# A change to a kernel

A Trainium2 kernel in raw Bass. Each change is traced through the code before it is run; then its result is given, and at the end why.

## The inputs

The reference program's inputs, by name, type and shape:

~~~text
x: float32 [1, 128, 256]
ctx_1024: float32 [1, 12544, 256]
L0_attn_w_attn: float32 [256, 768]
L0_attn_b_attn: float32 [768]
L0_attn_w_proj: float32 [256, 256]
L0_attn_b_proj: float32 [256]
L0_ffn_W: float32 [256, 256]
L0_ffn_b: float32 [256]
L0_ffn_V_r: float32 [256, 32]
L0_ffn_C: float32 [256, 32]
~~~

## The kernel

This version passes the check below.

~~~python
from contextlib import ExitStack
import concourse.bass as bass
from concourse import mybir
F32 = mybir.dt.float32
F32R = mybir.dt.float32r
BF16 = mybir.dt.bfloat16
ALU = mybir.AluOpType
ACT = mybir.ActivationFunctionType
AX_X = mybir.AxisListType.X
P = 128
NHEAD = 16
EPS = 1e-5
MASKED = -1e30
STEP = 4
SLOTS = 8
RING = STEP * SLOTS
LAG = 3
SPLITS = 5
PROBS = 4
ENDING = 2
def perceiver_kernel(nc, x, ctx_rows, ctx_cols, w_qk, b_qk, w_v, b_v, w_proj, b_proj,
                     w_ffn, b_ffn, v_r, c_t, out):
    T, D = x.shape
    DC = D // P
    TILES = ctx_rows.shape[1] // D
    STEPS = -(-TILES // STEP)
    HD = D // NHEAD
    GROUPS = 4
    HM = NHEAD // GROUPS
    def head_of(j, m):
        return (m // 2) * (NHEAD // DC) + 2 * j + m % 2
    R = v_r.shape[0]
    SCALE = float(HD) ** -0.5
    assert T == P
    def tiles_of(s):
        return min(STEP, TILES - s * STEP)
    with ExitStack() as ctx:
        def sb(name, shape, dt=F32):
            return ctx.enter_context(nc.sbuf_tensor(name, shape, dt))
        def psum(name, shape):
            return ctx.enter_context(nc.psum_tensor(name, shape, F32))
        def sem(name):
            return ctx.enter_context(nc.semaphore(name))
        x0 = sb("x0", [P, D])
        x1 = sb("x1", [P, D])
        x1_bias = sb("x1_bias", [P, D])
        x2_bias = sb("x2_bias", [P, D])
        x3 = sb("x3", [P, D])
        centred = sb("centred", [P, D])
        rstd_diag = sb("rstd_diag", [P, P])
        normed_t = sb("normed_t", [P, DC, P])
        query_t = sb("query_t", [P, DC, P])
        bn = sb("bn", [P, 9])
        mean_var = sb("mean_var", [P, 2])
        minus_half = sb("minus_half", [P, 1])
        rstd = sb("rstd", [P, 1])
        rows_ring = sb("rows_ring", [P, RING, D])
        cols_ring = sb("cols_ring", [P, RING, DC, P])
        neg_max = sb("neg_max", [P, 2, STEP])
        sums = sb("sums", [P, 2, STEP])
        inv_sums = sb("inv_sums", [P, 2, STEP])
        probs = sb("probs", [P, PROBS, 2, STEP, P], F32R)
        rows_split = sb("rows_split", [P, SPLITS, STEP, 2, D], F32R)
        ident = sb("ident", [P, P])
        ident_bf = sb("ident_bf", [P, P], BF16)
        mask = sb("mask", [P, P], BF16)
        warm = sb("warm", [P, P], BF16)
        in_head = sb("in_head", [P, P // HD])
        parity = sb("parity", [P, 2])
        wqk_sb = sb("wqk_sb", [P, DC, 2 * DC, P])
        bqk_sb = sb("bqk_sb", [P, 2 * DC])
        wv_sb = sb("wv_sb", [P, DC, D])
        bv_sb = sb("bv_sb", [P, D])
        wproj_sb = sb("wproj_sb", [P, DC, D])
        bproj_sb = sb("bproj_sb", [P, D])
        wffn_sb = sb("wffn_sb", [P, DC, D])
        bffn_sb = sb("bffn_sb", [P, D])
        vr_sb = sb("vr_sb", [R, DC, P])
        ct_sb = sb("ct_sb", [R, D])
        q_t = sb("q_t", [P, DC, P])
        k_t = sb("k_t", [P, DC, 2, P])
        bq_scaled = sb("bq_scaled", [P, DC])
        v_pad = sb("v_pad", [P, DC, 2, HM, 32])
        head_max = sb("head_max", [P, GROUPS, HM])
        shifted = sb("shifted", [P, HM, P])
        head_exp = sb("head_exp", [P, GROUPS, HM, P])
        head_exp_t = sb("head_exp_t", [P, GROUPS, HM, P])
        head_sums = sb("head_sums", [P, DC, 2, HM])
        head_inv = sb("head_inv", [P, DC, 2, HM])
        head_inv_wide = sb("head_inv_wide", [P, DC, HM, 2, HD])
        inv_t = sb("inv_t", [P, DC, P])
        y_t = sb("y_t", [P, DC, P])
        proj_sums = sb("proj_sums", [P, DC])
        proj_means = sb("proj_means", [P, DC])
        wproj_centred = sb("wproj_centred", [P, DC, D])
        x1_bias_sum = sb("x1_bias_sum", [P, 1])
        x1_bias_mean = sb("x1_bias_mean", [P, 1])
        x1_bias_centred = sb("x1_bias_centred", [P, D])
        spent = sb("spent", [P, D])
        x2_centred_t = sb("x2_centred_t", [P, DC, P])
        bank = [psum(f"bank{i}", [P, 512]) for i in range(8)]
        scores = [bank[0], bank[1], bank[6], bank[7], bank[5]]
        weighted, weighted_end = bank[2], bank[6]
        turn = [bank[5], bank[6]]
        head_scores = [bank[0], bank[1], bank[3], bank[4]]
        low_rank_ps = bank[7]
        k_ps, q_ps, v_ps = [bank[2], bank[6]], [bank[5], bank[7]], bank[2]
        exp_t_ps = [bank[5], bank[6], bank[7], bank[5]]
        inv_ps = [bank[6], bank[7]]
        y_t_ps = [bank[3], bank[4]]
        x2_ps, x2_t_ps, ffn_ps = bank[0], [bank[1], bank[2]], bank[6]
        x_landed = sem("x_landed")
        warm_ready = sem("warm_ready")
        rows_landed = [sem(f"rows_landed{i}") for i in range(SLOTS)]
        cols_landed = [sem(f"cols_landed{i}") for i in range(SLOTS)]
        weights_landed = sem("weights_landed")
        consts_ready = sem("consts_ready")
        pads_ready = sem("pads_ready")
        bq_scaled_ready = sem("bq_scaled_ready")
        pool_step = sem("pool_step")
        dve_step = sem("dve_step")
        eps_ready = sem("eps_ready")
        stats_ready = sem("stats_ready")
        rstd_ready = sem("rstd_ready")
        centred_ready = sem("centred_ready")
        rstd_diag_ready = sem("rstd_diag_ready")
        turned = sem("turned")
        turn_copied = sem("turn_copied")
        turn_copied_first = sem("turn_copied_first")
        scores_ready = sem("scores_ready")
        max_ready = sem("max_ready")
        exps_ready = sem("exps_ready")
        inverted = sem("inverted")
        probs_high = sem("probs_high")
        probs_ready = sem("probs_ready")
        rows_high = sem("rows_high")
        rows_ready = sem("rows_ready")
        summed = sem("summed")
        x1_ready = sem("x1_ready")
        x1_bias_ready = sem("x1_bias_ready")
        x2_ready = sem("x2_ready")
        x2_bias_ready = sem("x2_bias_ready")
        q_ready = sem("q_ready")
        k_ready = sem("k_ready")
        v_ready = sem("v_ready")
        q_copied = sem("q_copied")
        k_copied = sem("k_copied")
        parity_ready = sem("parity_ready")
        v_copied = sem("v_copied")
        head_scores_ready = sem("head_scores_ready")
        head_max_ready = sem("head_max_ready")
        shifted_ready = sem("shifted_ready")
        head_exp_ready = sem("head_exp_ready")
        exp_turned = sem("exp_turned")
        exp_t_copied = [sem(f"exp_t_copied{j}") for j in range(GROUPS)]
        y_summed = sem("y_summed")
        head_inv_ready = sem("head_inv_ready")
        inv_spread = sem("inv_spread")
        inv_copied = sem("inv_copied")
        y_t_ready = sem("y_t_ready")
        low_rank_ready = sem("low_rank_ready")
        wffn_ready = sem("wffn_ready")
        act_step = sem("act_step")
        x1_bias_centred_ready = sem("x1_bias_centred_ready")
        wproj_centred_ready = sem("wproj_centred_ready")
        x2_t_ready = sem("x2_t_ready")
        x2_t_copied = sem("x2_t_copied")
        ffn_ready = sem("ffn_ready")
        x3_ready = sem("x3_ready")
        out_stored = sem("out_stored")
        weights = [(wqk_sb, w_qk), (bqk_sb, b_qk), (wv_sb, w_v), (bv_sb, b_v.to_broadcast([P, D])),
                   (wproj_sb, w_proj), (bproj_sb, b_proj.to_broadcast([P, D])), (wffn_sb, w_ffn), (bffn_sb, b_ffn.to_broadcast([P, D])),
                   (vr_sb, v_r), (ct_sb, c_t)]
        NCONSTS = 5
        WARM_START, WARM_X, WARM_QUERY, WARM_EXPS, WARM_TURNS = 4, 3, 1, 5, (2, 2)
        block = ctx.enter_context(nc.Block())
        @block.sync
        def _(sp):
            sp.dma_start(x0[:], x).then_inc(x_landed, 16)
            def load_cols(s):
                slot, n = s % SLOTS, tiles_of(s)
                if s >= SLOTS:
                    sp.wait_ge(scores_ready, s - SLOTS + 1)
                sp.dma_start(cols_ring[:, slot * STEP:slot * STEP + n].rearrange("p t c e -> p (t c e)"),
                             ctx_cols[:, s * STEP * D:(s * STEP + n) * D]).then_inc(cols_landed[slot], 16)
            def load_rows(s):
                slot, n = s % SLOTS, tiles_of(s)
                if s >= SLOTS:
                    sp.wait_ge(rows_ready, s - SLOTS + 1)
                sp.dma_start(rows_ring[:, slot * STEP:slot * STEP + n].rearrange("p t d -> p (t d)"),
                             ctx_rows[:, s * STEP * D:(s * STEP + n) * D]).then_inc(rows_landed[slot], 16)
            load_cols(0)
            load_cols(1)
            load_rows(0)
            for s in range(2, STEPS):
                load_cols(s)
                load_rows(s - 1)
            load_rows(STEPS - 1)
            for dst, src in weights:
                sp.dma_start(dst[:], src).then_inc(weights_landed, 16)
            sp.wait_ge(x3_ready, 1)
            sp.dma_start(out, x3[:]).then_inc(out_stored, 16)
            sp.wait_ge(out_stored, 16)
        @block.gpsimd
        def _(pool):
            pool.memset(ident[:], 0.0).then_inc(pool_step, 1)
            pool.memset(ident_bf[:], 0.0).then_inc(pool_step, 1)
            pool.memset(mask[:], 0.0).then_inc(pool_step, 1)
            pool.memset(in_head[:], 1.0).then_inc(pool_step, 1)
            pool.memset(minus_half[:], -0.5).then_inc(consts_ready, 1)
            pool.wait_ge(pool_step, 4)
            pool.affine_select(out=ident[:], in_=ident[:], compare_op=ALU.not_equal, fill=1.0, base=0,
                               pattern=[[-1, P]], channel_multiplier=1).then_inc(consts_ready, 1)
            pool.affine_select(out=ident_bf[:], in_=ident_bf[:], compare_op=ALU.not_equal, fill=1.0, base=0,
                               pattern=[[-1, P]], channel_multiplier=1).then_inc(consts_ready, 1)
            pool.affine_select(out=mask[:], in_=mask[:], compare_op=ALU.is_ge, fill=MASKED, base=0,
                               pattern=[[-1, P]], channel_multiplier=1).then_inc(consts_ready, 1)
            pool.affine_select(out=in_head[:], in_=in_head[:], compare_op=ALU.is_ge, fill=0.0, base=0,
                               pattern=[[-HD, P // HD]], channel_multiplier=1).then_inc(pool_step, 1)
            pool.wait_ge(pool_step, 5)
            pool.affine_select(out=in_head[:], in_=in_head[:], compare_op=ALU.is_ge, fill=0.0, base=HD - 1,
                               pattern=[[HD, P // HD]], channel_multiplier=-1).then_inc(consts_ready, 1)
            pool.wait_ge(consts_ready, NCONSTS)
            def inverse_std(n):
                pool.wait_ge(stats_ready, n + 1)
                pool.tensor_tensor(rstd[:], mean_var[:, 1:2], minus_half[:], ALU.pow).then_inc(rstd_ready, 1)
            inverse_std(0)
            pool.memset(v_pad[:], 0.0).then_inc(pads_ready, 1)
            for s in range(STEPS):
                n, slot, b = tiles_of(s), s % SLOTS, s % SPLITS
                pool.wait_ge(rows_high, s + 1)
                pool.tensor_tensor(rows_split[:, b, 0:n, 1, :], rows_ring[:, slot * STEP:slot * STEP + n, :],
                                   rows_split[:, b, 0:n, 0, :].bitcast(F32), ALU.subtract).then_inc(rows_ready, 1)
            pool.wait_ge(weights_landed, 16 * len(weights))
            pool.tensor_scalar(bq_scaled[:], bqk_sb[:, 0:DC], SCALE, None, ALU.mult).then_inc(bq_scaled_ready, 1)
            inverse_std(1)
            inverse_std(2)
        @block.tensor
        def _(pe):
            def turn_normed(n):
                pe.wait_ge(centred_ready, n + 1)
                pe.wait_ge(rstd_diag_ready, n + 1)
                for c in range(DC):
                    pe.matmul(turn[c][:, 0:P], centred[:, c * P:(c + 1) * P], rstd_diag[:],
                              start=True, stop=True).then_inc(turned, 1)
            def score(s):
                n, slot = tiles_of(s), s % SLOTS
                into = scores[s % len(scores)]
                pe.wait_ge(cols_landed[slot], 16 * (s // SLOTS + 1))
                if s >= len(scores):
                    pe.wait_ge(probs_ready, s - len(scores) + 1)
                for t in range(n):
                    for c in range(DC):
                        if s == 0 and t == 0 and c == 1:
                            pe.wait_ge(turn_copied, 1)
                        last = pe.matmul(into[:, t * P:(t + 1) * P], cols_ring[:, slot * STEP + t, c, :],
                                         query_t[:, c, :], start=(c == 0), stop=(c == DC - 1))
                last.then_inc(scores_ready, 1)
            def weigh(s):
                n, b, pb = tiles_of(s), s % SPLITS, s % PROBS
                pe.wait_ge(rows_ready, s + 1)
                pe.wait_ge(probs_ready, s + 1)
                for t in range(n):
                    if s < STEPS - ENDING:
                        pe.matmul(weighted[:], probs[:, pb, 0, t, :],
                                  rows_split[:, b, t].rearrange("p i d -> p (i d)"),
                                  start=(s == 0 and t == 0), stop=False, skip_group_check=True)
                        last = pe.matmul(weighted[:, 0:D], probs[:, pb, 1, t, :], rows_split[:, b, t, 0, :],
                                         start=False, stop=(s == STEPS - ENDING - 1 and t == n - 1),
                                         skip_group_check=True)
                    else:
                        for i in range(2):
                            pe.matmul(weighted_end[:, 0:D], probs[:, pb, 0, t, :], rows_split[:, b, t, i, :],
                                      start=(s == STEPS - ENDING and t == 0 and i == 0), stop=False,
                                      skip_group_check=True)
                        last = pe.matmul(weighted_end[:, 0:D], probs[:, pb, 1, t, :], rows_split[:, b, t, 0, :],
                                         start=False, stop=(s == STEPS - 1 and t == n - 1), skip_group_check=True)
                last.then_inc(summed, 1)
            def keep_warm(count, into=turn[0][:]):
                for _ in range(count):
                    pe.matmul(into, warm[:], warm[:].unsqueeze(1).to_broadcast([P, 4, P]), start=True, stop=True)
            def mask_scores(j):
                pe.matmul(head_scores[j][:], ident_bf[:], mask[:].unsqueeze(1).to_broadcast([P, HM, P]),
                          start=True, stop=False, skip_group_check=True)
            pe.wait_ge(warm_ready, 1)
            keep_warm(WARM_START)
            pe.wait_ge(consts_ready, NCONSTS)
            mask_scores(2)
            mask_scores(3)
            keep_warm(WARM_X)
            turn_normed(0)
            keep_warm(WARM_QUERY, scores[1][:])
            pe.wait_ge(turn_copied_first, 1)
            for s in range(STEPS + LAG):
                if s < STEPS:
                    score(s)
                if s >= LAG:
                    weigh(s - LAG)
            pe.wait_ge(probs_ready, STEPS)
            mask_scores(0)
            pe.wait_ge(weights_landed, 16 * len(weights))
            for c in range(DC):
                pe.matmul(low_rank_ps[:, c * D:(c + 1) * D], vr_sb[:, c, :], ct_sb[:], start=(c == 0), stop=False,
                          skip_group_check=True)
            for c in range(DC):
                last = pe.matmul(low_rank_ps[:, c * D:(c + 1) * D], ident[:], wffn_sb[:, c, :], start=False,
                                 stop=(c == DC - 1), skip_group_check=True)
            last.then_inc(low_rank_ready, 1)
            pe.wait_ge(x1_ready, 1)
            turn_normed(1)
            mask_scores(1)
            pe.wait_ge(turn_copied_first, 2)
            for n in [DC, 0, DC + 1, 1]:
                if n == 1:
                    pe.wait_ge(wffn_ready, 1)
                ps = q_ps[n][:, 0:P] if n < DC else k_ps[n - DC][:, 0:P]
                for c in range(DC):
                    if n == DC and c == 1:
                        pe.wait_ge(turn_copied, 2)
                    last = pe.matmul(ps, wqk_sb[:, c, n, :], normed_t[:, c, :], start=(c == 0), stop=(c == DC - 1))
                last.then_inc(q_ready if n < DC else k_ready, 1)
            def values(c):
                return pe.matmul(v_ps[:, 0:D], normed_t[:, c, :], wv_sb[:, c, :], start=(c == 0),
                                 stop=(c == DC - 1), skip_group_check=True)
            for m in range(HM):
                pe.wait_ge(k_copied, m // 2 + 1)
                pe.wait_ge(q_copied, m // 2 + 1)
                for j in range(GROUPS):
                    rows = slice(32 * j, 32 * j + 32)
                    last = pe.matmul(head_scores[j][:, m * P:(m + 1) * P], q_t[rows, m // 2, :],
                                     k_t[rows, m // 2, m % 2, :], start=False, stop=True, skip_group_check=True)
                    if m == HM - 1:
                        last.then_inc(head_scores_ready, 1)
            values(0)
            values(1).then_inc(v_ready, 1)
            keep_warm(WARM_EXPS, exp_t_ps[0][:])
            def turn_exps(j):
                pe.wait_ge(head_exp_ready, j + 1)
                for m in range(HM):
                    last = pe.transpose(exp_t_ps[j][:, m * P:(m + 1) * P], head_exp[:, j, m, :], ident[:])
                last.then_inc(exp_turned, 1)
            def weigh_values(j):
                c, e = j // 2, j % 2
                pe.wait_ge(exp_t_copied[j], 1)
                for m in range(HM):
                    last = pe.matmul(y_t_ps[c][32 * m:32 * m + 32, 0:P], v_pad[:, c, e, m, :],
                                     head_exp_t[:, j, m, :], start=(e == 0), stop=(e == 1), skip_group_check=True)
                last.then_inc(y_summed, 1)
            def spread_inverse(c):
                pe.wait_ge(head_inv_ready, c + 1)
                pe.matmul(inv_ps[c][:, 0:P], head_inv_wide[:, c].rearrange("p m e d -> p (m e d)"), ident[:],
                          start=True, stop=True).then_inc(inv_spread, 1)
            turn_exps(0)
            keep_warm(WARM_TURNS[0], exp_t_ps[1][:])
            turn_exps(1)
            pe.matmul(x2_ps[:, 0:D], ident[:], x1_bias[:], start=True, stop=False, skip_group_check=True)
            pe.wait_ge(x1_bias_centred_ready, 1)
            pe.wait_ge(v_copied, 2)
            for c in range(DC):
                pe.matmul(x2_t_ps[c][:, 0:P], x1_bias_centred[:, c * P:(c + 1) * P], ident[:], start=True, stop=False,
                          skip_group_check=True)
            turn_exps(2)
            weigh_values(0)
            keep_warm(WARM_TURNS[1], exp_t_ps[3][:])
            turn_exps(3)
            weigh_values(1)
            spread_inverse(0)
            weigh_values(2)
            spread_inverse(1)
            weigh_values(3)
            pe.wait_ge(wproj_centred_ready, 1)
            def project_turned(c, i):
                return pe.matmul(x2_t_ps[c][:, 0:P], wproj_centred[:, i, c * P:(c + 1) * P], y_t[:, i, :],
                                 start=False, stop=(i == DC - 1), skip_group_check=True)
            def project(i):
                return pe.matmul(x2_ps[:, 0:D], y_t[:, i, :], wproj_sb[:, i, :], start=False,
                                 stop=(i == DC - 1), skip_group_check=True)
            pe.wait_ge(y_t_ready, 1)
            project(0)
            project_turned(0, 0)
            project_turned(1, 0)
            pe.wait_ge(y_t_ready, 2)
            project_turned(0, 1).then_inc(x2_t_ready, 1)
            project(1).then_inc(x2_ready, 1)
            project_turned(1, 1).then_inc(x2_t_ready, 1)
            for c in range(DC):
                pe.wait_ge(x2_t_copied, c + 1)
                last = pe.matmul(ffn_ps[:, 0:D], x2_centred_t[:, c, :], wffn_sb[:, c, :], start=(c == 0),
                                 stop=(c == DC - 1))
            last.then_inc(ffn_ready, 1)
        @block.scalar
        def _(act):
            def copy_turn(n, dst):
                act.wait_ge(turned, DC * n + 1)
                act.copy(dst[:, 0, :], turn[0][:, 0:P]).then_inc(turn_copied_first, 1)
            def split_rows(s):
                n, slot, b = tiles_of(s), s % SLOTS, s % SPLITS
                act.wait_ge(rows_landed[slot], 16 * (s // SLOTS + 1))
                if s >= SPLITS:
                    act.wait_ge(summed, s - SPLITS + 1)
                act.copy(rows_split[:, b, 0:n, 0, :], rows_ring[:, slot * STEP:slot * STEP + n, :])\
                   .then_inc(rows_high, 1)
            def exponents(s):
                n, b, on = tiles_of(s), s % 2, scores[s % len(scores)]
                act.wait_ge(max_ready, s + 1)
                if s >= 2:
                    act.wait_ge(inverted, s - 1)
                for t in range(n):
                    last = act.activation(on[:, t * P:(t + 1) * P], on[:, t * P:(t + 1) * P], ACT.Exp,
                                          bias=neg_max[:, b, t:t + 1], accum_out=sums[:, b, t:t + 1])
                last.then_inc(exps_ready, 1)
            copy_turn(0, query_t)
            for s in range(STEPS):
                split_rows(s)
                exponents(s)
            act.wait_ge(weights_landed, 16 * len(weights))
            act_links = [0]
            def act_link(ins):
                act_links[0] += 1
                ins.then_inc(act_step, 1)
                act.wait_ge(act_step, act_links[0])
            for c in range(DC):
                act_link(act.activation(spent[:], wproj_sb[:, c, :], ACT.Identity, accum_out=proj_sums[:, c:c + 1]))
            act_link(act.mul(proj_means[:], proj_sums[:], -1.0 / D))
            for c in range(DC):
                last = act.activation(wproj_centred[:, c, :], wproj_sb[:, c, :], ACT.Identity,
                                      bias=proj_means[:, c:c + 1])
            last.then_inc(wproj_centred_ready, 1)
            copy_turn(1, normed_t)
            act.wait_ge(low_rank_ready, 1)
            act.copy(wffn_sb[:].rearrange("p c o -> p (c o)"), low_rank_ps[:]).then_inc(wffn_ready, 1)
            act.wait_ge(x1_bias_ready, 1)
            act_link(act.activation(spent[:], x1_bias[:], ACT.Identity, accum_out=x1_bias_sum[:]))
            act_link(act.mul(x1_bias_mean[:], x1_bias_sum[:], -1.0 / D))
            act.activation(x1_bias_centred[:], x1_bias[:], ACT.Identity, bias=x1_bias_mean[:])\
               .then_inc(x1_bias_centred_ready, 1)
            act.wait_ge(bq_scaled_ready, 1)
            for c in range(DC):
                act.wait_ge(q_ready, c + 1)
                act.activation(q_t[:, c, :], q_ps[c][:, 0:P], ACT.Identity, bias=bq_scaled[:, c:c + 1], scale=SCALE)\
                   .then_inc(q_copied, 1)
            def exps_by_head(j):
                act.wait_ge(head_max_ready, j + 1)
                for m in range(HM):
                    last = act.activation(head_exp[:, j, m, :], head_scores[j][:, m * P:(m + 1) * P], ACT.Exp,
                                          bias=head_max[:, j, m:m + 1], accum_out=head_sums[:, j // 2, j % 2, m:m + 1])
                last.then_inc(head_exp_ready, 1)
            def exps_shifted(j):
                act.wait_ge(shifted_ready, 1)
                act.activation(head_exp[:, j], shifted[:], ACT.Exp).then_inc(head_exp_ready, 1)
            def copy_exp_t(j):
                act.wait_ge(exp_turned, j + 1)
                act.copy(head_exp_t[:, j].rearrange("p m q -> p (m q)"), exp_t_ps[j][:])\
                   .then_inc(exp_t_copied[j], 1)
            exps_by_head(0)
            exps_shifted(1)
            exps_by_head(2)
            exps_by_head(3)
            copy_exp_t(2)
            copy_exp_t(3)
            for c in range(DC):
                act.wait_ge(x2_t_ready, c + 1)
                act.copy(x2_centred_t[:, c, :], x2_t_ps[c][:, 0:P]).then_inc(x2_t_copied, 1)
        @block.vector
        def _(dve):
            link_count = [0]
            def link(ins):
                link_count[0] += 1
                ins.then_inc(dve_step, 1)
                dve.wait_ge(dve_step, link_count[0])
            def layer_norm(n, src):
                link(dve.bn_stats(bn[:, 0:6], src))
                dve.bn_aggr(mean_var[:], bn[:]).then_inc(stats_ready, 1)
                dve.wait_ge(stats_ready, n + 1)
                if n == 2:
                    return
                dve.tensor_scalar(centred[:], src, mean_var[:, 0:1], None, ALU.subtract).then_inc(centred_ready, 1)
                dve.wait_ge(rstd_ready, n + 1)
                dve.tensor_scalar(rstd_diag[:], ident[:], rstd[:, 0:1], None, ALU.mult).then_inc(rstd_diag_ready, 1)
            def copy_turn(n, dst):
                dve.wait_ge(turned, DC * n + 2)
                dve.tensor_copy(dst[:, 1, :], turn[1][:, 0:P]).then_inc(turn_copied, 1)
            dve.memset(warm[:], 0.0).then_inc(warm_ready, 1)
            dve.memset(bn[:, 6:8], 0.0).then_inc(eps_ready, 1)
            dve.memset(bn[:, 8:9], EPS * D).then_inc(eps_ready, 1)
            dve.wait_ge(eps_ready, 2)
            dve.wait_ge(consts_ready, NCONSTS)
            dve.wait_ge(x_landed, 16)
            layer_norm(0, x0[:])
            copy_turn(0, query_t)
            def invert(s):
                n, b = tiles_of(s), s % 2
                dve.wait_ge(exps_ready, s + 1)
                dve.reciprocal(inv_sums[:, b, 0:n], sums[:, b, 0:n]).then_inc(inverted, 1)
            def maximum(s):
                n, b = tiles_of(s), s % 2
                dve.wait_ge(scores_ready, s + 1)
                if s >= 2:
                    dve.wait_ge(exps_ready, s - 1)
                dve.tensor_reduce(neg_max[:, b, 0:n],
                                  scores[s % len(scores)][:, 0:n * P].rearrange("p (t q) -> p t q", q=P),
                                  AX_X, ALU.max, negate=True).then_inc(max_ready, 1)
            def normalize(s):
                n, b, pb, on = tiles_of(s), s % 2, s % PROBS, scores[s % len(scores)]
                if s >= PROBS:
                    dve.wait_ge(summed, s - PROBS + 1)
                dve.wait_ge(inverted, s + 1)
                dve.tensor_tensor(probs[:, pb, 0, 0:n, :], on[:, 0:n * P].rearrange("p (t q) -> p t q", q=P),
                                  inv_sums[:, b, 0:n].unsqueeze(2).to_broadcast([P, n, P]),
                                  ALU.mult).then_inc(probs_high, 1)
                dve.wait_ge(probs_high, s + 1)
                for t in range(n):
                    last = dve.scalar_tensor_tensor(probs[:, pb, 1, t, :], on[:, t * P:(t + 1) * P],
                                                    inv_sums[:, b, t:t + 1], probs[:, pb, 0, t, :].bitcast(F32),
                                                    ALU.mult, ALU.subtract)
                last.then_inc(probs_ready, 1)
            for s in range(STEPS + 1):
                if s >= 1:
                    invert(s - 1)
                if s < STEPS:
                    maximum(s)
                if s >= 1:
                    normalize(s - 1)
            dve.tensor_reduce(parity[:], in_head[:].rearrange("p (h e) -> p e h", e=2), AX_X, ALU.add)\
               .then_inc(parity_ready, 1)
            dve.wait_ge(weights_landed, 16 * len(weights))
            dve.wait_ge(summed, STEPS - ENDING)
            link(dve.tensor_tensor(x0[:], weighted[:, D:2 * D], x0[:], ALU.add))
            link(dve.tensor_tensor(x0[:], weighted[:, 0:D], x0[:], ALU.add))
            dve.wait_ge(summed, STEPS)
            dve.tensor_tensor(x1[:], weighted_end[:, 0:D], x0[:], ALU.add).then_inc(x1_ready, 1)
            dve.wait_ge(x1_ready, 1)
            layer_norm(1, x1[:])
            dve.tensor_tensor(x1_bias[:], x1[:], bproj_sb[:], ALU.add).then_inc(x1_bias_ready, 1)
            copy_turn(1, normed_t)
            dve.wait_ge(parity_ready, 1)
            for c in range(DC):
                dve.wait_ge(k_ready, c + 1)
                for e in range(2):
                    last = dve.tensor_scalar(k_t[:, c, e, :], k_ps[c][:, 0:P], bqk_sb[:, DC + c:DC + c + 1],
                                             parity[:, e:e + 1], ALU.add, ALU.mult)
                last.then_inc(k_copied, 1)
            def copy_exp_t(j):
                dve.wait_ge(exp_turned, j + 1)
                dve.tensor_copy(head_exp_t[:, j].rearrange("p m q -> p (m q)"), exp_t_ps[j][:])\
                   .then_inc(exp_t_copied[j], 1)
            def by_head(tile):
                return tile[:].rearrange("p (m k) -> p m k", k=P)
            def maximum_of_heads(j):
                dve.wait_ge(head_scores_ready, j + 1)
                dve.tensor_reduce(head_max[:, j, :], by_head(head_scores[j]), AX_X, ALU.max, negate=True)\
                   .then_inc(head_max_ready, 1)
            def invert_sums(c):
                link(dve.reciprocal(head_inv[:, c], head_sums[:, c]))
                dve.tensor_copy(head_inv_wide[:, c], head_inv[:, c].rearrange("p e m -> p m e").unsqueeze(3)
                                .to_broadcast([P, HM, 2, HD])).then_inc(head_inv_ready, 1)
            def copy_inverse(c):
                dve.wait_ge(inv_spread, c + 1)
                dve.tensor_copy(inv_t[:, c, :], inv_ps[c][:, 0:P]).then_inc(inv_copied, 1)
            def finish_y(c):
                dve.wait_ge(y_summed, 2 * c + 2)
                dve.wait_ge(inv_copied, c + 1)
                dve.tensor_tensor(y_t[:, c, :], y_t_ps[c][:, 0:P], inv_t[:, c, :], ALU.mult).then_inc(y_t_ready, 1)
            maximum_of_heads(0)
            maximum_of_heads(1)
            dve.wait_ge(head_max_ready, 2)
            dve.tensor_tensor(shifted[:], by_head(head_scores[1]),
                              head_max[:, 1, :].unsqueeze(2).to_broadcast([P, HM, P]),
                              ALU.add).then_inc(shifted_ready, 1)
            maximum_of_heads(2)
            maximum_of_heads(3)
            dve.wait_ge(v_ready, 1)
            dve.wait_ge(pads_ready, 1)
            v_view = v_ps[:, 0:D].rearrange("p (c e m d) -> p c e m d", c=DC, e=2, d=HD)
            bv_view = bv_sb[:].rearrange("p (c e m d) -> p c e m d", c=DC, e=2, d=HD)
            for e in range(2):
                dve.tensor_tensor(v_pad[:, :, e, :, e * HD:(e + 1) * HD], v_view[:, :, e], bv_view[:, :, e],
                                  ALU.add).then_inc(v_copied, 1)
            copy_exp_t(0)
            dve.wait_ge(head_exp_ready, 2)
            link(dve.tensor_reduce(head_sums[:, 0, 1, :], head_exp[:, 1], AX_X, ALU.add))
            invert_sums(0)
            copy_exp_t(1)
            dve.wait_ge(head_exp_ready, 4)
            invert_sums(1)
            copy_inverse(0)
            finish_y(0)
            copy_inverse(1)
            finish_y(1)
            dve.wait_ge(x2_ready, 1)
            layer_norm(2, x2_ps[:, 0:D])
            dve.tensor_tensor(x2_bias[:], x2_ps[:, 0:D], bffn_sb[:], ALU.add).then_inc(x2_bias_ready, 1)
            dve.wait_ge(ffn_ready, 1)
            dve.wait_ge(x2_bias_ready, 1)
            dve.wait_ge(rstd_ready, 3)
            dve.scalar_tensor_tensor(x3[:], ffn_ps[:, 0:D], rstd[:, 0:1], x2_bias[:], ALU.mult, ALU.add)\
               .then_inc(x3_ready, 1)
def kernel(**inputs):
    import numpy as np
    import concourse.bacc as bacc
    from concourse import mybir as mb
    from concourse.bass_utils import run_bass_kernel_spmd
    x = np.asarray(inputs["x"])[0]
    context = np.asarray(inputs["ctx_1024"])[0]
    w_attn = np.asarray(inputs["L0_attn_w_attn"])
    b_attn = np.asarray(inputs["L0_attn_b_attn"])
    D = x.shape[1]
    DC, TILES = D // P, context.shape[0] // P
    def chunked(w):
        return np.ascontiguousarray(w.reshape(-1, P, w.shape[-1]).transpose(1, 0, 2))
    dims = np.arange(D).reshape(DC, 2 * DC, 2, D // NHEAD)
    by_group = dims.transpose(1, 0, 2, 3).reshape(D)
    by_pair = dims.reshape(DC, DC, 2, 2, D // NHEAD).transpose(1, 0, 3, 2, 4).reshape(D)
    tiles = context.reshape(TILES, P, DC, P)
    arrays = {
        "x": x,
        "ctx_rows": tiles.transpose(1, 0, 2, 3).reshape(P, TILES * D),
        "ctx_cols": tiles.transpose(3, 0, 2, 1).reshape(P, TILES * D),
        "w_qk": chunked(w_attn[:, 0:2 * D]).reshape(P, DC, 2 * DC, P),
        "b_qk": b_attn[0:2 * D].reshape(2 * DC, P).T,
        "w_v": chunked(w_attn[:, 2 * D:][:, by_group]),
        "b_v": b_attn[None, 2 * D:][:, by_group],
        "w_proj": chunked(np.asarray(inputs["L0_attn_w_proj"])[by_pair]),
        "b_proj": np.asarray(inputs["L0_attn_b_proj"])[None],
        "w_ffn": chunked(np.asarray(inputs["L0_ffn_W"]).T),
        "b_ffn": np.asarray(inputs["L0_ffn_b"])[None],
        "v_r": np.asarray(inputs["L0_ffn_V_r"]).T.reshape(-1, DC, P),
        "c_t": np.asarray(inputs["L0_ffn_C"]).T,
    }
    arrays = {f"{name}_dram": np.ascontiguousarray(a) for name, a in arrays.items()}
    nc = bacc.Bacc("TRN2", target_bir_lowering=False, num_devices=1)
    args = [nc.dram_tensor(name, a.shape, mb.dt.from_np(a.dtype), kind="ExternalInput").ap()
            for name, a in arrays.items()]
    out = nc.dram_tensor("out_dram", x.shape, mb.dt.from_np(x.dtype), kind="ExternalOutput").ap()
    perceiver_kernel(nc, *args, out)
    result = run_bass_kernel_spmd(nc, [arrays], core_ids=[0])
    return result.results[0]["out_dram"][None]
~~~

## The check

Each version is built for the chip and then run in the instruction-level simulator with its race detector on. The run must end, and the outputs must be finite and agree with the reference within bounds. A version can fail by a data race, a semaphore race, a deadlock, NaN or inf, wrong values, a read of memory that it has not written, or a refusal by the build. The simulator fills memory that was never written with NaN and refuses most reads of bytes that still belong to an earlier tile.

## Change 1, to the kernel above

~~~diff
--- before.py
+++ after.py
@@ -46,8 +46,7 @@
         x1_bias = sb("x1_bias", [P, D])
         x2_bias = sb("x2_bias", [P, D])
         x3 = sb("x3", [P, D])
-        centred = sb("centred", [P, D])
-        rstd_diag = sb("rstd_diag", [P, P])
+        normed = sb("normed", [P, D])
         normed_t = sb("normed_t", [P, DC, P])
         query_t = sb("query_t", [P, DC, P])
         bn = sb("bn", [P, 9])
@@ -84,6 +83,7 @@
         head_max = sb("head_max", [P, GROUPS, HM])
         shifted = sb("shifted", [P, HM, P])
         head_exp = sb("head_exp", [P, GROUPS, HM, P])
+        folded = sb("folded", [P, HM, P // 2])
         head_exp_t = sb("head_exp_t", [P, GROUPS, HM, P])
         head_sums = sb("head_sums", [P, DC, 2, HM])
         head_inv = sb("head_inv", [P, DC, 2, HM])
@@ -105,8 +105,9 @@
         head_scores = [bank[0], bank[1], bank[3], bank[4]]
         low_rank_ps = bank[7]
         k_ps, q_ps, v_ps = [bank[2], bank[6]], [bank[5], bank[7]], bank[2]
-        exp_t_ps = [bank[5], bank[6], bank[7], bank[5]]
-        inv_ps = [bank[6], bank[7]]
+        exp_t_ps = [bank[5], bank[6], bank[7]]
+        exp_t_ends = [bank[5], bank[6]]
+        inv_ps = [bank[2][:, P:2 * P], bank[1][:, P:2 * P]]
         y_t_ps = [bank[3], bank[4]]
         x2_ps, x2_t_ps, ffn_ps = bank[0], [bank[1], bank[2]], bank[6]
         x_landed = sem("x_landed")
@@ -122,8 +123,7 @@
         eps_ready = sem("eps_ready")
         stats_ready = sem("stats_ready")
         rstd_ready = sem("rstd_ready")
-        centred_ready = sem("centred_ready")
-        rstd_diag_ready = sem("rstd_diag_ready")
+        normed_ready = sem("normed_ready")
         turned = sem("turned")
         turn_copied = sem("turn_copied")
         turn_copied_first = sem("turn_copied_first")
@@ -151,12 +151,17 @@
         head_max_ready = sem("head_max_ready")
         shifted_ready = sem("shifted_ready")
         head_exp_ready = sem("head_exp_ready")
+        head_exp_half = sem("head_exp_half")
+        fold_step = sem("fold_step")
+        sums_folded = sem("sums_folded")
         exp_turned = sem("exp_turned")
         exp_t_copied = [sem(f"exp_t_copied{j}") for j in range(GROUPS)]
+        exp_t_copied_end = sem("exp_t_copied_end")
         y_summed = sem("y_summed")
         head_inv_ready = sem("head_inv_ready")
         inv_spread = sem("inv_spread")
         inv_copied = sem("inv_copied")
+        inv_copied_end = sem("inv_copied_end")
         y_t_ready = sem("y_t_ready")
         low_rank_ready = sem("low_rank_ready")
         wffn_ready = sem("wffn_ready")
@@ -172,7 +177,7 @@
                    (wproj_sb, w_proj), (bproj_sb, b_proj.to_broadcast([P, D])), (wffn_sb, w_ffn), (bffn_sb, b_ffn.to_broadcast([P, D])),
                    (vr_sb, v_r), (ct_sb, c_t)]
         NCONSTS = 5
-        WARM_START, WARM_X, WARM_QUERY, WARM_EXPS, WARM_TURNS = 4, 3, 1, 5, (2, 2)
+        WARM_START, WARM_X, WARM_EXPS, WARM_TURN = 4, 2, 5, 2
         block = ctx.enter_context(nc.Block())
         @block.sync
         def _(sp):
@@ -224,8 +229,8 @@
             def inverse_std(n):
                 pool.wait_ge(stats_ready, n + 1)
                 pool.tensor_tensor(rstd[:], mean_var[:, 1:2], minus_half[:], ALU.pow).then_inc(rstd_ready, 1)
+            pool.memset(v_pad[:], 0.0).then_inc(pads_ready, 1)
             inverse_std(0)
-            pool.memset(v_pad[:], 0.0).then_inc(pads_ready, 1)
             for s in range(STEPS):
                 n, slot, b = tiles_of(s), s % SLOTS, s % SPLITS
                 pool.wait_ge(rows_high, s + 1)
@@ -234,15 +239,25 @@
             pool.wait_ge(weights_landed, 16 * len(weights))
             pool.tensor_scalar(bq_scaled[:], bqk_sb[:, 0:DC], SCALE, None, ALU.mult).then_inc(bq_scaled_ready, 1)
             inverse_std(1)
+            pool.wait_ge(head_exp_ready, 2)
+            pool.tensor_tensor(folded[:], head_exp[:, 1, :, 0:P // 2], head_exp[:, 1, :, P // 2:P], ALU.add)\
+                .then_inc(fold_step, 1)
+            width, folds = P // 4, 1
+            while width > 1:
+                pool.wait_ge(fold_step, folds)
+                pool.tensor_tensor(folded[:, :, 0:width], folded[:, :, 0:width], folded[:, :, width:2 * width],
+                                   ALU.add).then_inc(fold_step, 1)
+                width, folds = width // 2, folds + 1
+            pool.wait_ge(fold_step, folds)
+            pool.tensor_tensor(head_sums[:, 0, 1, :].unsqueeze(2), folded[:, :, 0:1], folded[:, :, 1:2], ALU.add)\
+                .then_inc(sums_folded, 1)
             inverse_std(2)
         @block.tensor
         def _(pe):
             def turn_normed(n):
-                pe.wait_ge(centred_ready, n + 1)
-                pe.wait_ge(rstd_diag_ready, n + 1)
                 for c in range(DC):
-                    pe.matmul(turn[c][:, 0:P], centred[:, c * P:(c + 1) * P], rstd_diag[:],
-                              start=True, stop=True).then_inc(turned, 1)
+                    pe.wait_ge(normed_ready, DC * n + c + 1)
+                    pe.transpose(turn[c][:, 0:P], normed[:, c * P:(c + 1) * P], ident[:]).then_inc(turned, 1)
             def score(s):
                 n, slot = tiles_of(s), s % SLOTS
                 into = scores[s % len(scores)]
@@ -289,7 +304,6 @@
             mask_scores(3)
             keep_warm(WARM_X)
             turn_normed(0)
-            keep_warm(WARM_QUERY, scores[1][:])
             pe.wait_ge(turn_copied_first, 1)
             for s in range(STEPS + LAG):
                 if s < STEPS:
@@ -342,16 +356,29 @@
             def weigh_values(j):
                 c, e = j // 2, j % 2
                 pe.wait_ge(exp_t_copied[j], 1)
+                if j == GROUPS - 1:
+                    pe.wait_ge(exp_t_copied_end, 1)
                 for m in range(HM):
                     last = pe.matmul(y_t_ps[c][32 * m:32 * m + 32, 0:P], v_pad[:, c, e, m, :],
                                      head_exp_t[:, j, m, :], start=(e == 0), stop=(e == 1), skip_group_check=True)
                 last.then_inc(y_summed, 1)
             def spread_inverse(c):
                 pe.wait_ge(head_inv_ready, c + 1)
-                pe.matmul(inv_ps[c][:, 0:P], head_inv_wide[:, c].rearrange("p m e d -> p (m e d)"), ident[:],
-                          start=True, stop=True).then_inc(inv_spread, 1)
+                pe.matmul(inv_ps[c], head_inv_wide[:, c].rearrange("p m e d -> p (m e d)"), ident[:],
+                          start=False, stop=True, skip_group_check=True).then_inc(inv_spread, 1)
+            def turn_end(h):
+                if h == 0:
+                    pe.wait_ge(exp_t_copied[0], 1)
+                    pe.wait_ge(head_exp_half, 1)
+                else:
+                    pe.wait_ge(exp_t_copied[1], 1)
+                    pe.wait_ge(head_exp_ready, GROUPS)
+                for m in range(2):
+                    last = pe.transpose(exp_t_ends[h][:, m * P:(m + 1) * P], head_exp[:, GROUPS - 1, 2 * h + m, :],
+                                        ident[:])
+                last.then_inc(exp_turned, 1)
             turn_exps(0)
-            keep_warm(WARM_TURNS[0], exp_t_ps[1][:])
+            keep_warm(WARM_TURN, exp_t_ps[1][:])
             turn_exps(1)
             pe.matmul(x2_ps[:, 0:D], ident[:], x1_bias[:], start=True, stop=False, skip_group_check=True)
             pe.wait_ge(x1_bias_centred_ready, 1)
@@ -361,12 +388,12 @@
                           skip_group_check=True)
             turn_exps(2)
             weigh_values(0)
-            keep_warm(WARM_TURNS[1], exp_t_ps[3][:])
-            turn_exps(3)
+            turn_end(0)
             weigh_values(1)
+            turn_end(1)
             spread_inverse(0)
+            spread_inverse(1)
             weigh_values(2)
-            spread_inverse(1)
             weigh_values(3)
             pe.wait_ge(wproj_centred_ready, 1)
             def project_turned(c, i):
@@ -380,8 +407,8 @@
             project_turned(0, 0)
             project_turned(1, 0)
             pe.wait_ge(y_t_ready, 2)
+            project(1).then_inc(x2_ready, 1)
             project_turned(0, 1).then_inc(x2_t_ready, 1)
-            project(1).then_inc(x2_ready, 1)
             project_turned(1, 1).then_inc(x2_t_ready, 1)
             for c in range(DC):
                 pe.wait_ge(x2_t_copied, c + 1)
@@ -444,6 +471,8 @@
                 for m in range(HM):
                     last = act.activation(head_exp[:, j, m, :], head_scores[j][:, m * P:(m + 1) * P], ACT.Exp,
                                           bias=head_max[:, j, m:m + 1], accum_out=head_sums[:, j // 2, j % 2, m:m + 1])
+                    if j == GROUPS - 1 and m == 1:
+                        last.then_inc(head_exp_half, 1)
                 last.then_inc(head_exp_ready, 1)
             def exps_shifted(j):
                 act.wait_ge(shifted_ready, 1)
@@ -457,7 +486,11 @@
             exps_by_head(2)
             exps_by_head(3)
             copy_exp_t(2)
-            copy_exp_t(3)
+            act.wait_ge(exp_turned, GROUPS + 1)
+            act.copy(head_exp_t[:, GROUPS - 1, 2:HM].rearrange("p m q -> p (m q)"), exp_t_ends[1][:, 0:2 * P])\
+               .then_inc(exp_t_copied_end, 1)
+            act.wait_ge(inv_spread, DC)
+            act.copy(inv_t[:, DC - 1, :], inv_ps[DC - 1]).then_inc(inv_copied_end, 1)
             for c in range(DC):
                 act.wait_ge(x2_t_ready, c + 1)
                 act.copy(x2_centred_t[:, c, :], x2_t_ps[c][:, 0:P]).then_inc(x2_t_copied, 1)
@@ -474,9 +507,11 @@
                 dve.wait_ge(stats_ready, n + 1)
                 if n == 2:
                     return
-                dve.tensor_scalar(centred[:], src, mean_var[:, 0:1], None, ALU.subtract).then_inc(centred_ready, 1)
                 dve.wait_ge(rstd_ready, n + 1)
-                dve.tensor_scalar(rstd_diag[:], ident[:], rstd[:, 0:1], None, ALU.mult).then_inc(rstd_diag_ready, 1)
+                for c in range(DC):
+                    half = slice(c * P, (c + 1) * P)
+                    dve.tensor_scalar(normed[:, half], src[:, half], mean_var[:, 0:1], rstd[:, 0:1],
+                                      ALU.subtract, ALU.mult).then_inc(normed_ready, 1)
             def copy_turn(n, dst):
                 dve.wait_ge(turned, DC * n + 2)
                 dve.tensor_copy(dst[:, 1, :], turn[1][:, 0:P]).then_inc(turn_copied, 1)
@@ -484,7 +519,6 @@
             dve.memset(bn[:, 6:8], 0.0).then_inc(eps_ready, 1)
             dve.memset(bn[:, 8:9], EPS * D).then_inc(eps_ready, 1)
             dve.wait_ge(eps_ready, 2)
-            dve.wait_ge(consts_ready, NCONSTS)
             dve.wait_ge(x_landed, 16)
             layer_norm(0, x0[:])
             copy_turn(0, query_t)
@@ -521,6 +555,7 @@
                     maximum(s)
                 if s >= 1:
                     normalize(s - 1)
+            dve.wait_ge(consts_ready, NCONSTS)
             dve.tensor_reduce(parity[:], in_head[:].rearrange("p (h e) -> p e h", e=2), AX_X, ALU.add)\
                .then_inc(parity_ready, 1)
             dve.wait_ge(weights_landed, 16 * len(weights))
@@ -554,12 +589,8 @@
                 link(dve.reciprocal(head_inv[:, c], head_sums[:, c]))
                 dve.tensor_copy(head_inv_wide[:, c], head_inv[:, c].rearrange("p e m -> p m e").unsqueeze(3)
                                 .to_broadcast([P, HM, 2, HD])).then_inc(head_inv_ready, 1)
-            def copy_inverse(c):
-                dve.wait_ge(inv_spread, c + 1)
-                dve.tensor_copy(inv_t[:, c, :], inv_ps[c][:, 0:P]).then_inc(inv_copied, 1)
             def finish_y(c):
                 dve.wait_ge(y_summed, 2 * c + 2)
-                dve.wait_ge(inv_copied, c + 1)
                 dve.tensor_tensor(y_t[:, c, :], y_t_ps[c][:, 0:P], inv_t[:, c, :], ALU.mult).then_inc(y_t_ready, 1)
             maximum_of_heads(0)
             maximum_of_heads(1)
@@ -577,15 +608,20 @@
                 dve.tensor_tensor(v_pad[:, :, e, :, e * HD:(e + 1) * HD], v_view[:, :, e], bv_view[:, :, e],
                                   ALU.add).then_inc(v_copied, 1)
             copy_exp_t(0)
-            dve.wait_ge(head_exp_ready, 2)
-            link(dve.tensor_reduce(head_sums[:, 0, 1, :], head_exp[:, 1], AX_X, ALU.add))
+            copy_exp_t(1)
+            dve.wait_ge(head_exp_ready, 1)
+            dve.wait_ge(sums_folded, 1)
             invert_sums(0)
-            copy_exp_t(1)
-            dve.wait_ge(head_exp_ready, 4)
+            dve.wait_ge(head_exp_ready, GROUPS)
             invert_sums(1)
-            copy_inverse(0)
+            dve.wait_ge(exp_turned, GROUPS)
+            dve.tensor_copy(head_exp_t[:, GROUPS - 1, 0:2].rearrange("p m q -> p (m q)"), exp_t_ends[0][:, 0:2 * P])\
+               .then_inc(exp_t_copied[GROUPS - 1], 1)
+            dve.wait_ge(inv_spread, 1)
+            dve.tensor_copy(inv_t[:, 0, :], inv_ps[0]).then_inc(inv_copied, 1)
+            dve.wait_ge(inv_copied, 1)
             finish_y(0)
-            copy_inverse(1)
+            dve.wait_ge(inv_copied_end, 1)
             finish_y(1)
             dve.wait_ge(x2_ready, 1)
             layer_norm(2, x2_ps[:, 0:D])
~~~

### Trace

1. The hunks, in order.
- `centred` and `rstd_diag` give way to `normed`; `folded` [P, 4, 64] is new.
- Banks: `exp_t_ends` = banks 5, 6; `inv_ps[0]` = bank2[:, 128:256], `inv_ps[1]` = bank1[:, 128:256].
- Semaphores: `normed_ready` replaces two; new are `head_exp_half`, `fold_step`, `sums_folded`, `exp_t_copied_end`, `inv_copied_end`.
- Warm counts change; the warm-up into `scores[1]` goes.
- Pool: `v_pad` memset earlier; a fold tree writes `head_sums[:, 0, 1, :]`.
- PE: `turn_normed` transposes; `weigh_values(3)` gains a wait; `spread_inverse` has `start=False`; `turn_end`; new order; `project(1)` earlier.
- ACT: `head_exp_half` increment; copy of heads 2, 3 of group 3; copy of `inv_ps[1]`.
- DVE: fused normalisation; `consts_ready` wait moved; new tail.

2. Sizes. `low_rank_ps[:]` (512 columns) is copied into `wffn_sb` of DC·D, and `values(0)`, `values(1)` fix DC = 2. So D = 256, HD = 16, HM = 4.

3. Normalisation. `normed[:, half]` = (src − mean)·rstd, both scalars fp32 in SBUF. `normed_ready` reaches 1, 2 at n = 0 and 3, 4 at n = 1, matching `DC * n + c + 1`. DVE overwrites `normed` at n = 1 only after `copy_turn(0)` waited `turned` ≥ 2. Pool's second write of `rstd` waits `stats_ready` 2, incremented by a DVE instruction that follows `link` and `x1_ready` waits. The first `turn[0]` transposes follow `keep_warm` on PE itself. `ident` is covered by PE's `consts_ready` wait; DVE no longer reads `ident`, and `in_head` keeps its wait before `parity`.

4. Removed `keep_warm(WARM_QUERY, scores[1][:])`: it carried no wait or increment. `score` starts each column block with `start=(c == 0)`, so bank 1 needs no earlier clear.

5. Fold. `head_exp_ready` goes 1 (group 0), 2 (`exps_shifted(1)`), 3, 4. Pool waits 2, folds 128 → 64 (`fold_step` 1). Loop: width 32 waits 1; 16 waits 2; 8 waits 3; 4 waits 4; 2 waits 5, giving 6; exit with width 1, folds 6. The last add waits 6 and sums columns 0 and 1. Every read of `folded` is of columns written one step before, under a wait. All operands are SBUF. ACT's `accum_out` writes `head_sums[:, 0, 0]`, `[:, 1, 0]`, `[:, 1, 1]`, disjoint from Pool's slice. DVE's `invert_sums(0)` waits `head_exp_ready` 1 and `sums_folded` 1. `inverse_std(2)` comes later and needs `stats_ready` 3, which follows the fold; no cycle forms.

6. `turn_end`. `exp_turned` goes 1, 2, 3 for `turn_exps(0..2)`, 4 for `turn_end(0)`, 5 for `turn_end(1)`. h = 0 writes bank 5 after `exp_t_copied[0]` (DVE's read of bank 5 done) and `head_exp_half`. That increment sits on the m = 1 activation, and the final increment on m = 3, so each has one. The Trainium skill, "PSUM — Partial Sum Buffer", states ScalarE's queue is strict FIFO, and m = 0 precedes m = 1 there. h = 1 writes bank 6 after `exp_t_copied[1]` and `head_exp_ready` 4. DVE copies bank 5 after `exp_turned` 4; ACT copies bank 6 after 5; `weigh_values(3)` waits both copies.

7. `y_t_ps` = banks 3, 4 = `head_scores[2]`, `[3]`. `weigh_values(0)` follows `turn_exps(2)` (`head_exp_ready` 3). `weigh_values(2)` follows `turn_end(1)` (`head_exp_ready` 4). Both banks are free of ACT reads by then.

8. Values with `start=False` in `spread_inverse`. Bank 2: `values(0)` clears the bits, `values` set columns 0:256, then `x2_t_ps[1][:, 0:P]` with `start=True` clears the bank and sets 0:128. The same PSUM page states a matmul without the start flag overwrites where the bit is clear, so columns 128:256 are overwritten. Bank 1: `x2_t_ps[0]` start clears it likewise. The open `x2_t_ps` groups keep their bits, so `project_turned` still accumulates.

9. Prior readers of those banks. Bank 2 was read by DVE for `v_pad`; PE waited `v_copied` 2. Bank 1 was read by DVE's `shifted` and maximum; `turn_exps(1)` waited `head_exp_ready` 2, which follows `shifted_ready`. Ordered.

10. DVE's read of `inv_ps[0]` (bank 2). It waits `inv_spread` 1. Next PE write to bank 2 is `project_turned(1, 0)`, after `pe.wait_ge(y_t_ready, 1)`. `y_t_ready` 1 comes from `finish_y(0)`, which follows `dve.wait_ge(inv_copied, 1)`. `spread_inverse(1)` meanwhile writes bank 1, another bank. Closed.

11. ACT's read of `inv_ps[1]` (bank 1): `act.wait_ge(inv_spread, DC)` then `act.copy(inv_t[:, DC - 1, :], inv_ps[DC - 1])`, incrementing `inv_copied_end`. Which PE write to bank 1 comes next? `project_turned(0, 0)` writes `x2_t_ps[0][:, 0:P]`, bank 1, all 128 partitions. PE's waits between `spread_inverse(1)` and it:
- `exp_t_copied[2]`, `exp_t_copied[3]`, `exp_t_copied_end`: the ACT ones are incremented by instructions before the `inv_ps[1]` copy.
- `wproj_centred_ready`: met long before.
- `y_t_ready` 1: from `finish_y(0)`, behind `inv_copied` and `y_summed` 2, not behind `inv_copied_end`.

`dve.wait_ge(inv_copied_end, 1)` stands after `finish_y(0)`, so it guards only `y_t_ready` 2 and thus `project_turned(0, 1)`. Nothing orders ACT's read of bank1[128:256] against PE's write of bank1[0:128]. The columns are disjoint, but the same PSUM page states two engines on one bank × quadrant collide whatever the columns. The pairing is crossed: the bank DVE reads is guarded by `y_t_ready` 1, the bank ACT reads is not. In the passing version `inv_ps` lay in banks 6, 7, apart from `x2_t_ps`.

12. Remaining places. `project(1)` still follows `y_t_ready` 2. DVE's `layer_norm(2)` now reads bank 0 while PE writes banks 1, 2: different banks. ACT copies bank 1 at `x2_t_ready` 1 while PE writes bank 2. `ffn_ps` (bank 6) is written after `x2_t_copied`, which comes after ACT's bank 6 copy, already waited by `weigh_values(3)`.

13. Deadlock test. `turn_end(0)` needs DVE's `copy_exp_t(0)` and ACT's group 3 exps, neither behind later PE work. DVE `invert_sums(1)` needs ACT, and what stands before it on DVE needs earlier PE work and Pool's fold. `spread_inverse(0)`, `(1)` precede `weigh_values(2)`; ACT's bank 6 copy needs `exp_turned` 5, already issued. `finish_y(0)` needs `y_summed` 2 from `weigh_values(1)`. All waits are met.

14. Weighing. The counts, the fold and the accumulation bits hold. The one open pair is step 11: ACT's copy out of bank 1 and `project_turned(0, 0)` into bank 1, with no semaphore path between them on any schedule. Whether they overlap in time depends on timing, and a detector judging bytes alone would let it pass; the check names bank conflicts among races. The forecast is a PSUM bank conflict on bank 1.

Verdict before the run: it fails with a data race (chance of passing: 27 in 100).

### Result

The version failed with a data race.

~~~text
PsumBankConflict: PSUM bank conflict (core 0): PE WRITE(bank1) and the earlier Activation READ(bank1) both use PSUM bank 1, partitions 0-31, and nothing orders them: the earlier instruction is Activation instruction #152 and engine PE is only synchronized with Activation instructions through #151.
Prior Instruction I-1144 : ACT TensorCopy wait:S[inv_spread]>=2 out=[dt.float32@inv_t_set+128:[[256, 128], [1, 128]]] in=[dt.float32@bank1_set+128:[[512, 128], [1, 128]]]  update:S[inv_copied_end]++1
Current Instruction I-868 :  PE Matmult out=[dt.float32@bank1_set:[[512, 128], [1, 128]]] in=[dt.float32@y_t_set:[[256, 128], [1, 128]], dt.float32@wproj_centred_set:[[512, 128], [1, 128]]] start_tensor_calc=False stop_tensor_calc=False tile_size=(128, 128) tile_position=(0, 0) 
~~~

## Trying a fix

Step 11 found this fault: Activation instruction #152, I-1144, reads `bank1` columns 128:256, and Matmult I-868, `project_turned(0, 0)`, writes columns 0:128 knowing Activation only through #151. A repair must make PE wait for `inv_copied_end`; exchanging the banks would only move the clash to `project_turned(1, 0)`.

~~~diff
--- before.py
+++ after.py
@@ -405,4 +405,5 @@
             pe.wait_ge(y_t_ready, 1)
             project(0)
+            pe.wait_ge(inv_copied_end, 1)
             project_turned(0, 0)
             project_turned(1, 0)
~~~

The ACT copy increments `inv_copied_end` once, on completion, so the new wait orders the bank 1 read before every later PE write there. No cycle forms: the copy needs `inv_spread` 2 and `exp_turned` 5, both issued earlier by PE. DVE's wait for the same count stays valid. `project(0)` writes bank 0 and needs no new wait. Bank 2 is already guarded by `y_t_ready` 1. The remaining risk is a later fault hidden by this one. Chance of passing: 91 in 100.

The patched version passed the check.

The pass confirms that the wait closes the bank 1 conflict, that the conflict hid no second fault that the check finds, and that no deadlock follows; the patched version was not run on a chip. The patch cures the fault and gives up only the overlap of ACT's copy with `project_turned(0, 0)` and the matmuls queued behind it. The sentence that a repair "must make PE wait for `inv_copied_end`" is too strong: `dve.wait_ge(inv_copied_end, 1)` placed before `finish_y(0)` would order it too, through PE's wait for `y_t_ready` 1.

## Why change 1 failed

The deciding rule comes from the Trainium skill, "PSUM — Partial Sum Buffer": two engines must be kept apart per bank × quadrant, even at disjoint columns. Before the change `inv_ps` lay in banks 6 and 7, apart from `x2_t_ps`, and DVE did both copies. On a chip an overlap would, by that page, raise `PSUM_COLLISION` and likely give ACT wrong values for `inv_t`.

The trace in hindsight. Step 11 decided it and holds. One remark in step 14 is false: the check's text does not name bank conflicts among races, it lists only a data race and a semaphore race. The forecast itself rests on step 11 and holds. The result settles the doubt in step 14 about a detector "judging bytes alone": the conflict is reported by bank and partitions although the columns are disjoint. The pass of the patched version agrees with steps 5, 8 and 13 on the fold, the `start=False` overwrite and the waits.

To carry over. When a change packs a new PSUM region into spare columns of a bank, list the accesses to that bank by each engine, reads and writes alike. Check that a semaphore path orders every two of them that come from different engines and touch the same 32-partition quadrant, since disjoint columns do not separate them. Here the pair was ACT's read of the region and the next PE write to the bank.
